# A change to a kernel

A Trainium2 kernel in raw Bass. Each change is traced through the code before it is run; then its result is given, and at the end why.

## The inputs

From the reference program:

~~~python
kernel_name = 'mk_hybrid_d1_jaxref_r8_0af0e0'
~~~

The reference program's inputs, by name, type and shape:

~~~text
L0_attn_a_x: float32 [2, 2048, 128]
L0_attn_a_w_a: float32 [128, 128]
L0_attn_a_w_x: float32 [128, 128]
L0_attn_a_w_out: float32 [128, 64]
L0_attn_a_mat_v_real: float32 [64, 64]
L0_attn_a_mat_v_imag: float32 [64, 64]
L0_attn_a_last_hidden_real: float32 [64]
L0_attn_a_last_hidden_imag: float32 [64]
L0_attn_b_W_qkv: float32 [384, 128]
L0_attn_b_W_out: float32 [128, 128]
L0_ffn_norm_weight: float32 [128]
L0_ffn_router_weight: float32 [16, 128]
L0_ffn_router_bias: float32 [16]
L0_ffn_fc1_weight: float32 [16, 512, 128]
L0_ffn_fc1_bias: float32 [16, 512]
L0_ffn_fc2_weight: float32 [16, 128, 512]
L0_ffn_fc2_bias: float32 [16, 128]
~~~

## The kernel

This version passes the check below. Parts that the changes do not touch are left out, as marked.

~~~python
from contextlib import ExitStack
import concourse.bass as bass
from concourse import mybir
F32 = mybir.dt.float32
BF16 = mybir.dt.bfloat16
F16 = mybir.dt.float16
I32 = mybir.dt.int32
U32 = mybir.dt.uint32
ALU = mybir.AluOpType
ACT = mybir.ActivationFunctionType
AX = mybir.AxisListType
P = 128
EPS = 1e-5
class Count:
    def __init__(self, engine, sem):
        self.engine, self.sem, self.n = engine, sem, 0
    def did(self, instruction):
        instruction.then_inc(self.sem, 1)
        self.n += 1
    def settle(self):
        self.engine.wait_ge(self.sem, self.n)
    def step(self, instruction):
        self.did(instruction)
        self.settle()
def build(nc, x, wa, wx, wo, vr, vi, vrT, viT, h0r, h0i, wqkvT, woutT, nw, rwT, rb, f1T, f1b, f2T, f2b, out):
    NB, LT, D = x.shape
    INNER = vr.shape[0]
    NTOK = NB * LT
    NT = NTOK // P
    TPG = 4
    NG = NT // TPG
    GW = TPG * P
    NK = LT // GW
    LEVELS = LT.bit_length() - 1
    NE = rwT.shape[1]
    NF = f1T.shape[2]
    FT = NF // P
    CAP = NTOK // NE
    TW = D + NE
    NCH = P // NE
    FIRST = 4
    tab = [nc.dram_tensor(f"tab{f}", [NTOK, TW], F32).ap() for f in range(2)]
    acc = [nc.dram_tensor(f"acc{i}", [NTOK, D], F32).ap() for i in range(2)]
    outf = out.rearrange("b t d -> (b t) d")
    cntd = [nc.dram_tensor(f"cntd{f}", [P, GW], F32).ap() for f in range(2)]
    with ExitStack() as ctx:
        def sb(name, shape, dt=F32):
            return ctx.enter_context(nc.sbuf_tensor(name, shape, dt))
        def sem(name):
            return ctx.enter_context(nc.semaphore(name))
        ps = ctx.enter_context(nc.psum_tensor("ps", [P, 8, GW], F32))
        xs = sb("xs", [P, NT, D])
# ... lines 53 to 55 left out
        ident = sb("ident", [P, P])
        ones = sb("ones", [P, P])
        bst = sb("bst", [P, NT, 6])
# ... lines 59 to 62 left out
        VV = sb("VV", [INNER, 4, INNER])
        RT = sb("RT", [P, P])
        Rm = sb("Rm", [P, P])
        XX = sb("XX", [P, 2, P])
        Zm = sb("Zm", [P, P])
        BD = sb("BD", [P, 3, P])
# ... lines 69 to 71 left out
        def carve(n):
            off[0] += n
            return arena[:, off[0] - n:off[0]]
        av = carve(2 * LT).rearrange("p (c t) -> p c t", c=2)
        lev = carve(2 * LT).rearrange("p (c t) -> p c t", c=2)
        SS = carve(2 * LT).rearrange("p (c t) -> p c t", c=2)
        cI = SS[:, 0, 0:10 * P].rearrange("p (i d) -> p i d", i=10)
        XN = [[lev[:, 0, 1024:1536], lev[:, 0, 0:512], SS[:, 0, 1280:1792], SS[:, 1, 768:1280]],
              [lev[:, 1, 1024:1536], lev[:, 1, 0:512], SS[:, 1, 256:768], SS[:, 1, 1280:1792]]]
        XN = [[tiles.rearrange("p (t d) -> p t d", d=D) for tiles in row] for row in XN]
        PX = SS[:, 1, 0:2 * P].rearrange("p (i d) -> p i d", i=2)
        XC = carve(2 * (LT + 1)).rearrange("p (c t) -> p c t", c=2)
# ... lines 84 to 88 left out
        xrows = xs[:, :, :].rearrange("p (b j) d -> p b j d", b=NB)
        MB = tbf[:, 3600:3600 + 3 * 2 * D].rearrange("p (i b d) -> p i b d", i=3, b=NB)
# ... lines 91 to 102 left out
        same = sb("same", [P, P], F16)
        before = sb("before", [P, P], F16)
# ... lines 105 to 118 left out
        L = carve(GW)
# ... lines 120 to 131 left out
        RX = 8
        AHEAD = (RX - 1, RX - 2)
        XE = carve(RX * 2 * TW).rearrange("p (r h w) -> p r h w", r=RX, h=2)
# ... lines 135 to 142 left out
        HD = 8
        NH = D // HD
# ... lines 145 to 148 left out
        HW = GW // 2
# ... lines 150 to 152 left out
        VR = carve(HD * GW).rearrange("p (i t) -> p i t", i=HD)
# ... lines 154 to 160 left out
        RS = tbf[:, HD * GW:(HD + 1) * GW]
        QS = tbf[:, 0:HD * GW].rearrange("p (i t) -> p i t", i=HD)
        wb_in = sem("wb_in")
        ND = 7
        NORMED = (0, NG, NG + ND, 2 * NG + ND)
# ... lines 166 to 173 left out
        BY_POOL = (2, 4, 6, 7)
        def even_slot(i):
            return 2 + BY_POOL.index(i) if i in BY_POOL else sum(j not in BY_POOL for j in range(i)) % 2
        kn = ps[:, 3, :]
        def sums_of(r):
            return slice(HW * r + 1, HW * r + HW + 1)
        def last_of(r):
            return slice(HW * r + HW, HW * r + HW + 1)
        def sums_for(j, r):
            a = ring[:, j, HW * r:HW * r + HW + 1]
            return bass.AP(a.tensor, a.offset, [list(a.ap[0]), [1, HW], [1, 2]])
        def by_pairs(v):
            return v.rearrange("p (m t) -> p m t", t=2)
# ... lines 187 to 200 left out
        HALF_NG = NG // 2
# ... lines 202 to 207 left out
        NR = 32
        BITS = 10
        SPLIT = NR - 2
        DCOL = 5 * GW // 8
        NCOUNT = NR + 2
# ... lines 213 to 222 left out
        u_ready, u_used, s_ready = sem("u_ready"), sem("u_used"), sem("s_ready")
        lev_ready, raw_ready = sem("lev_ready"), sem("raw_ready")
        ao_ready, x1_ready = sem("ao_ready"), sem("x1_ready")
        PAIRS = (3.9,) * 8 + (3.4, 2.2)
        SLOPES = (3.9, 3.4, 2.2)
        N_PAIR, N_LAST = len(PAIRS), 2
        UNITS = [(i, part) for i in range(N_PAIR) for part in ("form", "square", "apply")]
        UNITS += [(i, part) for i in range(N_PAIR, N_PAIR + N_LAST) for part in ("form", "apply")]
        AT_ROOT, AT_FIRST, AT_STEP = 8, 12, 6
        BY_BLOCK = 2
        TOP = 6
        NTOP = LT >> TOP
        STRIDES = [1 << j for j in range(NTOP.bit_length() - 1)]
# ... lines 236 to 241 left out
        def level_done(lv):
            return (NK - 1) * BY_BLOCK + lv
        U_CHUNKS = [(0, GW // 2), (GW // 2, GW // 2)] + [(k * GW, GW) for k in range(1, NK)]
        block = ctx.enter_context(nc.Block())
        NSP = 3
        NACT = 3
        def store_gates(queue, f, q):
            queue.wait_ge(tab_ready, f + 1)
            queue.dma_start(tab[f][q * 1024:(q + 1) * 1024, D:TW].rearrange("(t p) w -> p t w", p=P), tb[:, 8 * q:8 * q + 8, D:TW]
                            ).then_inc(tab_stored, 16)
        def spread_counts(queue, f, c, done):
            queue.dma_start(csg[c * NE:(c + 1) * NE, :].rearrange("q (e t) -> q e t", e=NE),
                            cntd[f][c * NE:(c + 1) * NE, :].rearrange("e (q t) -> q e t", q=NE)).then_inc(done, 16)
        def load_x(queue, g):
            b, k = divmod(g, NK)
            queue.dma_start(xs[:, g * TPG:(g + 1) * TPG, :],
                            x[b, k * GW:(k + 1) * GW, :].rearrange("(t p) d -> p t d", p=P)).then_inc(x_in[g], 16)
        @block.sync
        def _(sp):
# ... lines 261 to 266 left out
            for b in range(NB):
                sp.dma_start(XC[64 * b:64 * b + 64, 0, 0:1], h0r).then_inc(h0_in, 16)
                sp.dma_start(XC[64 * b:64 * b + 64, 1, 0:1], h0i).then_inc(h0_in, 16)
            for i in range(4):
                sp.dma_start(VV[:, i, :], vr if i < 2 else vi).then_inc(wo_in, 16)
            sp.wait_ge(consts, 2)
            for b in range(NB):
                sp.dma_start(MB[64 * b:64 * b + 64, 2, b, :], wo).then_inc(wo_in, 16)
            sp.dma_start(nwc[:, :], nw).then_inc(fb_in, 16)
            sp.dma_start(b1[:, :, :], f1b).then_inc(fb_in, 16)
# ... lines 277 to 290 left out
            def feed(f):
                sp.wait_ge(x1_ready if f == 0 else x3_ready, NG)
                sp.dma_start(b2[:, :, :], f2b.partition_broadcast(P)).then_inc(b2_in, 16)
                for g in range(NG):
                    sp.dma_start((outf if f else acc[0])[g * GW:(g + 1) * GW, :].rearrange("(t p) w -> p t w", p=P),
                                 xs[:, g * TPG:(g + 1) * TPG, :]).then_inc(base_in, 16)
                sp.wait_ge(normed, NORMED[1 + 2 * f] + ND)
                sp.wait_ge(normed_pool, (NG - ND) * (f + 1))
                for q in range(4):
                    sp.dma_start(tab[f][q * 1024:(q + 1) * 1024, 0:D].rearrange("(t p) w -> p t w", p=P), tb[:, 8 * q:8 * q + 8, 0:D]
                                 ).then_inc(tab_stored, 16)
                sp.wait_ge(cnt_ready, f + 1)
                sp.dma_start(cntd[f][:, :], cnt).then_inc(cnt_stored, 16)
                sp.wait_ge(cnt_stored, 16 * (f + 1))
                for c in range(NSP):
                    spread_counts(sp, f, c, seg_in)
                store_gates(sp, f, 0)
                store_gates(sp, f, 1)
                if f:
                    sp.wait_ge(base_in, 16 * NG * 2)
                    sp.wait_ge(out_scattered, 32 * NE)
                    return
                sp.wait_ge(scattered[0], 32 * NE // 2)
                for g in range(NG):
                    sp.dma_start(xs[:, g * TPG:(g + 1) * TPG, :], acc[0][g * GW:(g + 1) * GW, :].rearrange("(t p) w -> p t w", p=P)
                                 ).then_inc(acc_in[g], 16)
                sp.wait_ge(scattered[1], 32 * NE // 2)
                for g in range(NG):
                    sp.dma_start(acc1[:, g * TPG:(g + 1) * TPG, :], acc[1][g * GW:(g + 1) * GW, :].rearrange("(t p) w -> p t w", p=P)
                                 ).then_inc(acc_in[g], 16)
            feed(0)
            for n in range(NG):
                sp.wait_ge(v_kept, n + 1)
                for i in range(HD):
# ... lines 325 to 327 left out
                    rows = vT[e * NH:(e + 1) * NH, n % 2, :]
                    sp.dma_start(VR[:, i, :], rows.rearrange("h (a t) -> h a t", a=1).to_broadcast([NH, HD, GW])).then_inc(vr_in[i], 16)
            feed(1)
        @block.gpsimd
        def _(pool):
            G = Count(pool, gstep)
# ... lines 334 to 370 left out
            def level(even, odd, B, n):
                t1 = scratch[:, 0:2 * n].rearrange("p (c t) -> p c t", c=2)
                t2 = scratch[:, 2 * n:4 * n].rearrange("p (c t) -> p c t", c=2)
                G.did(pool.tensor_tensor(t1, odd[:, 0:1, :].to_broadcast([P, 2, n]), even, ALU.mult))
                G.step(pool.tensor_tensor(t2, odd[:, 1:2, :].to_broadcast([P, 2, n]), even, ALU.mult))
                G.did(pool.tensor_tensor(B[:, 0, :], t1[:, 0, :], t2[:, 1, :], ALU.subtract))
                pool.tensor_tensor(B[:, 1, :], t1[:, 1, :], t2[:, 0, :], ALU.add).then_inc(lev_ready, 1)
                G.settle()
            for k in range(NK):
# ... lines 380 to 383 left out
                A = av[:, :, k * GW:(k + 1) * GW]
                for i in range(BY_BLOCK):
                    n = GW >> (i + 1)
                    B = lev[:, :, lv_at[i + 1] + k * n:lv_at[i + 1] + (k + 1) * n]
                    level(A[:, :, 0::2], A[:, :, 1::2], B, n)
                    pool.wait_ge(lev_ready, k * BY_BLOCK + i + 1)
                    A = B
            for lv in range(BY_BLOCK + 1, TOP + 1):
                n = LT >> lv
                A = lev[:, :, lv_at[lv - 1]:lv_at[lv - 1] + 2 * n]
                level(A[:, :, 0::2], A[:, :, 1::2], lev[:, :, lv_at[lv]:lv_at[lv] + n], n)
                pool.wait_ge(lev_ready, level_done(lv))
            for j, d in enumerate(STRIDES[:-1]):
                A = over_top[j]
                level(A[:, :, d:NTOP - d], A[:, :, 2 * d:NTOP], over_top[j + 1][:, :, 2 * d:NTOP], NTOP - 2 * d)
                pool.wait_ge(lev_ready, level_done(TOP + j + 1))
            def feed(f):
                pool.wait_ge(zeroed, 16 * NG)
                pool.wait_ge(normed, NORMED[1 + 2 * f] + 1)
                pool.tensor_copy(ident16, ident[:, :]).then_inc(ident16_ready, 1)
                for g in range(ND, NG):
                    for j in range(g * TPG, (g + 1) * TPG):
# ... lines 406 to 425 left out
                def gather(s):
                    e, h = divmod(s, 2)
                    if s == 0:
                        pool.wait_ge(idx_ready, 2 * f + 1)
                    elif s == 2 * FIRST:
                        pool.wait_ge(idx_ready, 2 * f + 2)
                    if e >= RX and h == 0:
                        pool.wait_ge(y_ready, f * NE + e - RX + 1)
                    i = h * NE + e
                    pool.indirect_dma_start(out=XE[:, e % RX, h, :], out_offset=None, in_=tab[f],
                                            in_offset=bass.IndirectOffsetOnAxis(ap=idx[:, i:i + 1], axis=0)
                                            ).then_inc(xe_in[e % RX], 16)
# ... lines 438 to 465 left out
                if f:
                    return
                for g in range(1, NG, 2):
                    t = slice(g * TPG, (g + 1) * TPG)
                    pool.wait_ge(acc_in[g], 32)
                    pool.tensor_tensor(xs[:, t, :], xs[:, t, :], acc1[:, t, :], ALU.add).then_inc(x_ready_pool, 1)
            feed(0)
            for n in range(NG):
# ... lines 474 to 508 left out
        def _(act):
# ... lines 510 to 513 left out
            act.wait_ge(consts, 1)
            nc.scalar.activation(s_rt[:, 0:1], ident[:, 0:1], ACT.Sqrt)
            act.wait_ge(inv_in, 16 * 8)
            nc.scalar.activation(Zm[:, :], Rm[:, :], ACT.Square, accum_out=nrm[:, 0:1]).then_inc(nw_sq, 1)
            def root(run):
                act.wait_ge(vp_ready, run + 1)
                nc.scalar.activation(s_rt, s_vp, ACT.Sqrt).then_inc(root_ready, 1)
            def keep_xT(run, n, g):
                act.wait_ge(transposed, run * NG + n + 1)
                nc.scalar.activation(xT[:, g * GW:(g + 1) * GW], ps[:, 7, :], ACT.Copy).then_inc(xT_ready, 1)
# ... lines 524 to 544 left out
            def roots(k):
                act.wait_ge(mag_ready, k + 1)
                if k >= 1:
                    act.wait_ge(proj_used, k)
                nc.scalar.activation(rt2, mag, ACT.Sqrt).then_inc(rooted, 1)
            for b in range(NB):
                inverse(AT_FIRST - 1 + b)
                keep_xT(0, b, b * NK)
            for k in range(NK):
                at = AT_FIRST + AT_STEP * k
                if k >= 1:
                    roots(k - 1)
                for i, raw in enumerate((av[:, :, k * GW:(k + 1) * GW], XC[:, :, 1 + k * GW:1 + (k + 1) * GW])):
                    act.wait_ge(projected, 2 * k + i + 1)
                    nc.scalar.activation(raw, ps[:, 2 * i:2 * i + 2, :], ACT.Copy).then_inc(raw_ready, 1)
                    inverse(at + 2 * i + 1)
                    if k + 1 < NK:
                        keep_xT(0, 2 * (k + 1) + i, i * NK + k + 1)
                    act.wait_ge(raw_ready, 2 * k + i + 1)
                    last = nc.scalar.activation(sq[:, 2 * i:2 * i + 2, :], raw, ACT.Square)
                    if i == 1:
                        last.then_inc(squared, 1)
                    inverse(at + 2 * i + 2)
                inverse(at + 6)
            roots(NK - 1)
            inverse(len(UNITS))
            act.wait_ge(nw_newT, N_PAIR + N_LAST + 1)
            lo_, hi_ = slice(0, 64), slice(64, 128)
            for to, frm, scale in ((BD[lo_, 0, lo_], XX[lo_, 1, lo_], 1.0), (BD[hi_, 0, hi_], XX[hi_, 1, hi_], 1.0),
                                   (BD[lo_, 1, lo_], XX[lo_, 1, hi_], 1.0), (BD[hi_, 1, hi_], XX[hi_, 1, lo_], -1.0),
                                   (BD[lo_, 2, lo_], XX[lo_, 1, hi_], -1.0), (BD[hi_, 2, hi_], XX[hi_, 1, lo_], 1.0)):
                last = nc.scalar.activation(to, frm, ACT.Copy, scale=scale)
            last.then_inc(bd_ready, 1)
            act.wait_ge(mt_prod, 1)
            for b, r in enumerate((lo_, hi_)):
                nc.scalar.activation(MB[r, 0, b, :], ps[r, 7, 0:D], ACT.Copy)
                last = nc.scalar.activation(MB[r, 1, b, :], ps[r, 7, D:2 * D], ACT.Copy, scale=-1.0)
            last.then_inc(mt_ready, 1)
            for n in range(2 * NK):
                act.wait_ge(ao_ready, n + 1)
                nc.scalar.activation(xrows[:, :, 2 * n:2 * n + 2, :], ps[:, n, :].rearrange("p (t b d) -> p b t d", t=2, b=NB),
                                     ACT.Copy).then_inc(x1_ready, 1)
            def feed(f):
                run = 1 + 2 * f
                root(run)
                act.wait_ge(fb_in, 16 * (2 + NCH))
                for n in range(NG):
                    act.wait_ge(transposed, run * NG + n + 1)
                    nc.scalar.activation(xT[:, n * GW:(n + 1) * GW], ps[:, 6 + n % 2, :], ACT.Copy, scale=nwc[:, 0:1]
                                         ).then_inc(xT_ready, 1)
                act.wait_ge(exp_in, f + 1)
                nc.scalar.activation(exs, exs, ACT.Exp).then_inc(exped, 1)
                act.wait_ge(even_ready, f + 1)
                with act.Fori(0, SPLIT, BITS) as r:
                    for j in range(BITS):
                        act.wait_ge(cand_ready, r + (j + 1 + f * NR))
                        with nc.allow_low_precision(reason="sums of signs up to 256 are exact"):
                            nc.scalar.activation(eq[:, DCOL:GW], even[:, DCOL:GW], ACT.Sign, bias=tk[:, 0:1], scale=-1.0,
                                                 accum_out=sg[:, 0:1]).then_inc(signed, 1)
                if f == 0:
                    act.wait_ge(wb_in, 32)
                    act.wait_ge(consts, 4)
                    nc.scalar.activation(WV.rearrange("p (e h) -> p e h", e=HD), wqkv[:, 2, :].rearrange("p (h e) -> p e h", h=NH), ACT.Copy)
                    nc.scalar.activation(spread_heads.rearrange("p (e h) -> p e h", e=HD),
                                         sel[:, 0:1, 0:NH].to_broadcast([P, HD, NH]), ACT.Copy).then_inc(wv_ready, 1)
                act.wait_ge(cnt_stored, 16 * (f + 1))
                for c in range(NSP, NSP + NACT):
                    spread_counts(act, f, c, seg_in_act)
                store_gates(act, f, 2)
                store_gates(act, f, 3)
                act.wait_ge(seg_diff, f + 1)
                nc.scalar.activation(cd16.rearrange("p (e t) -> p e t", e=NE)[:, :, 0:31],
                                     ps[:, 3, :].rearrange("p (e t) -> p e t", e=NE)[:, :, 0:31], ACT.Copy).then_inc(cd_ready, 1)
                for e in range(NE):
                    n = f * NE + e
                    act.wait_ge(h_prod, n + 1)
                    if n >= 2:
                        act.wait_ge(y_prod, n - 1)
                    for t in range(FT):
                        last = nc.scalar.activation(hT[:, e % 2, t, :],
                                                    ps[:, 2 * (e % 2) + t // 2, (t % 2) * CAP:(t % 2 + 1) * CAP],
                                                    ACT.Gelu, bias=b1[:, e, t:t + 1])
                    last.then_inc(h_ready, 1)
            feed(0)
            root(2)
            def norm(n):
                if n >= 2:
                    act.wait_ge(transposed, 2 * NG + n - 1)
                for t in range(TPG):
                    j = n * TPG + t
                    last = nc.scalar.activation(stage[:, (n % 2) * TPG + t, :], xs[:, j, :], ACT.Identity,
                                                scale=s_r[:, j:j + 1], bias=s_d[:, j:j + 1])
                last.then_inc(normed, 1)
            act.wait_ge(shift_ready, 1)
            def exp_min(prod, bank, ex, ready, neg, exped, n):
                act.wait_ge(prod, n + 1)
                if n >= 1:
                    act.wait_ge(ready, n)
                nc.scalar.activation(ex, ps[:, bank, :], ACT.Relu, scale=-1.0).then_inc(neg, 1)
                act.wait_ge(neg, n + 1)
                nc.scalar.activation(ex, ex, ACT.Exp, scale=-1.0).then_inc(exped, 1)
            def spread(n):
                act.wait_ge(rden_ready, n + 1)
                if n >= 2:
                    act.wait_ge(rep_prod, n - 1)
                nc.scalar.activation(rd[:, n % 2, :, :, :],
                                     rden.rearrange("p (t a h) -> p t a h", t=TPG, a=1).to_broadcast([P, TPG, HD, NH]), ACT.Copy
                                     ).then_inc(rd_ready, 1)
            def keep_spread(n):
                act.wait_ge(rep_prod, n + 1)
                if n >= 1:
                    act.wait_ge(on_ready, n)
                nc.scalar.activation(RS, ps[:, 7, :], ACT.Copy).then_inc(rs_ready, 1)
            def keep_v(n):
                act.wait_ge(v_prod, n + 1)
                if n >= 2:
                    act.wait_ge(state_ready, (n - 1) * HD)
                    act.wait_ge(own_ready, n - 1)
                nc.scalar.activation(vT[:, n % 2, :], ps[:, 2, :], ACT.Copy).then_inc(v_kept, 1)
            def keep_k_even(n):
                act.wait_ge(k_ready, n + 1)
                if n >= 2:
                    act.wait_ge(kv_even_ready, len(BY_POOL) * (n - 1))
                    act.wait_ge(z_ready, n - 1)
                nc.scalar.activation(k_even[:, n % 2, :], kn[:, 0::2], ACT.Copy).then_inc(k_even_ready, 1)
# ... lines 670 to 688 left out
        def _(pe):
            pe.wait_ge(consts, 1)
            def transposes(run, n, tiles):
                if run % 2 and n >= ND:
                    pe.wait_ge(normed_pool, (run // 2) * (NG - ND) + n - ND + 1)
                else:
                    pe.wait_ge(normed, NORMED[run] + n + 1)
                bank = 6 + n % 2 if run else 7
                if run * NG + n >= (2 if run else 1):
                    pe.wait_ge(xT_ready, run * NG + n - (1 if run else 0))
                for t in range(TPG):
                    last = nc.tensor.transpose(ps[:, bank, t * P:(t + 1) * P], tiles(t), ident[:, :])
                last.then_inc(transposed, 1)
            pe.wait_ge(nw_sq, 1)
# ... lines 703 to 705 left out
            def inverse(upto):
                while done[0] < min(upto, len(UNITS)):
# ... lines 708 to 710 left out
                    if part == "form":
                        nc.tensor.matmul(ps[:, 6, 0:P], ident[:, :], cI[:, c if pair else 9, :], start=True, stop=False)
                        pe.wait_ge(nw_new, i + 1)
                        nc.tensor.matmul(ps[:, 6, 0:P], RT[:, :], XX[:, 0, :], start=False, stop=True).then_inc(nw_Y, 1)
                    elif part == "square":
                        pe.wait_ge(nw_newT, i + 1)
                        nc.tensor.matmul(ps[:, 4, 0:P], ident[:, :], cI[:, 3 + c, :], start=True, stop=False, skip_group_check=True)
                        nc.tensor.matmul(ps[:, 4, P:2 * P], cI[:, 6 + c, :], XX[:, 1, :], start=False, stop=False,
                                         skip_group_check=True)
                        pe.wait_ge(nw_Z, i + 1)
                        nc.tensor.matmul(ps[:, 4, 0:P], Zm[:, :], Zm[:, :], start=False, stop=False, skip_group_check=True)
                        nc.tensor.matmul(ps[:, 4, P:2 * P], Zm[:, :], XX[:, 1, :], start=False, stop=True,
                                         skip_group_check=True).then_inc(nw_mid, 1)
                    else:
                        if pair:
# ... lines 726 to 733 left out
                    done[0] += 1
            for b in range(NB):
                inverse(AT_FIRST - 1 + b)
                transposes(0, b, lambda t: XN[b][0][:, t, :])
            pe.wait_ge(wab_in, 32)
            for k in range(NK):
                at = AT_FIRST + AT_STEP * k
                pe.wait_ge(xT_ready, 2 * k + 2)
                for i in range(2):
                    if k >= 1:
                        pe.wait_ge(raw_ready, 2 * (k - 1) + i + 1)
                    for q in (2 * i, 2 * i + 1):
                        for b in range(NB):
                            last = nc.tensor.matmul(ps[64 * b:64 * b + 64, q, :], waT[:, q, :],
                                                    xT[:, (b * NK + k) * GW:(b * NK + k + 1) * GW], start=True, stop=True)
                    last.then_inc(projected, 1)
                    inverse(at + 2 * i + 1)
                    if k + 1 < NK:
                        transposes(0, 2 * (k + 1) + i, lambda t: XN[i][k + 1][:, t, :])
                    inverse(at + 2 * i + 2)
                inverse(at + 6)
            pe.wait_ge(wo_in, 16 * (2 + 4))
            pe.wait_ge(xT_ready, NG)
            nc.tensor.matmul(ps[:, 7, 0:D], VV[:, 0:2, :].rearrange("p a b -> p (a b)"), MB[0:64, 2, 0, :], start=True, stop=True)
            nc.tensor.matmul(ps[:, 7, D:2 * D], VV[:, 2:4, :].rearrange("p a b -> p (a b)"), MB[0:64, 2, 0, :],
                             start=True, stop=True).then_inc(mt_prod, 1)
            inverse(len(UNITS))
            pe.wait_ge(bd_ready, 1)
            pe.wait_ge(h0_in, 16 * 4)
            for c, (t0, w) in enumerate(U_CHUNKS):
                bank = 4 + 2 * (c % 2)
                if c == 1:
                    pe.wait_ge(mt_ready, 1)
                if c >= 2:
                    pe.wait_ge(u_used, c - 1)
                pe.wait_ge(proj_used, (t0 + w - 1) // GW + 1)
                xr, xi = XC[:, 0, t0:t0 + w], XC[:, 1, t0:t0 + w]
                nc.tensor.matmul(ps[:, bank, 0:w], BD[:, 0, :], xr, start=True, stop=False)
                nc.tensor.matmul(ps[:, bank, 0:w], BD[:, 2, :], xi, start=False, stop=True)
                nc.tensor.matmul(ps[:, bank + 1, 0:w], BD[:, 1, :], xr, start=True, stop=False)
                nc.tensor.matmul(ps[:, bank + 1, 0:w], BD[:, 0, :], xi, start=False, stop=True).then_inc(u_ready, 1)
            pe.wait_ge(u_used, len(U_CHUNKS))
            pe.wait_ge(raw_ready, 2 * NK)
            def way_out(n, t, i, lhs):
                return nc.tensor.matmul(ps[:, n, t * 2 * D:(t + 1) * 2 * D], lhs, MB[:, i, :, :].rearrange("p b d -> p (b d)"),
                                        start=(i == 2 and t == 0), stop=(i == 1), skip_group_check=True)
            for n in range(2 * NK):
                for t in range(2):
                    at = (2 * n + t) * P + 1
                    way_out(n, t, 2, XC[:, 0, at:at + P])
                    nc.tensor.matmul(ps[:, n, t * 2 * D:(t + 1) * 2 * D], ident[:, :], xrows[:, :, 2 * n + t, :],
                                     start=False, stop=False, skip_group_check=True)
            for n in range(2 * NK):
                pe.wait_ge(s_ready, n // 2 + 1)
                for t in range(2):
                    at = (2 * n + t) * P
                    for i in range(2):
                        last = way_out(n, t, i, SS[:, i, at:at + P])
                last.then_inc(ao_ready, 1)
            def feed(f):
                run = 1 + 2 * f
                for n in range(NG):
                    transposes(run, n, lambda t: tb[:, n * TPG + t, 0:D])
                pe.wait_ge(router_in, 32)
                pe.wait_ge(xT_ready, run * NG + NG)
                for i in range(2):
                    for c in range(4):
                        g = 2 * c + i
                        last = nc.tensor.matmul(ps[32 * c:32 * c + 32, 0, :], rwp[:, i, :], xT[:, g * GW:(g + 1) * GW],
                                                start=(i == 0), stop=(i == 1), skip_group_check=True)
                last.then_inc(logit_prod, 1)
                pe.wait_ge(logit_ready, f + 1)
                for q in range(TPG):
                    last = nc.tensor.transpose(ps[:, 1, q * P:(q + 1) * P], L[:, q * P:(q + 1) * P], ident[:, :])
                last.then_inc(logit_T, 1)
                def total(k):
                    if k == 0:
                        pe.wait_ge(counted, f * NCOUNT + 1)
                    else:
                        pe.wait_ge(cand_ready, k + f * NR)
                    nc.tensor.matmul(ps[:, 2, 0:1], big[:, :], cf[:, 1:2], start=True, stop=False)
                    pe.wait_ge(counted, k + (f * NCOUNT + 1))
                    nc.tensor.matmul(ps[:, 2, 0:1], big[:, :], cf[:, 0:1], start=False, stop=True).then_inc(totalled, 1)
                def total_of_both(k):
                    pe.wait_ge(cand_ready, k + f * NR)
                    nc.tensor.matmul(ps[:, 2, 0:1], big[:, :], cf[:, 2:3], start=True, stop=False)
                    pe.wait_ge(counted, k + (f * NCOUNT + 1))
                    nc.tensor.matmul(ps[:, 2, 0:1], big[:, :], cf[:, 0:1], start=False, stop=False)
                    pe.wait_ge(signed, k + f * SPLIT)
                    nc.tensor.matmul(ps[:, 2, 0:1], half_less[:, :], sg[:, 0:1], start=False, stop=True).then_inc(totalled, 1)
# ... lines 824 to 853 left out
                def turn(e):
                    n = f * NE + e
                    pe.wait_ge(xe_in[e % RX], 32 * (f * NE // RX + e // RX + 1))
                    if n >= 2:
                        pe.wait_ge(xeT_ready, n - 1)
                    for h in range(2):
                        last = nc.tensor.transpose(ps[:, 4 + e % 2, h * P:(h + 1) * P],
                                                   XE[:, e % RX, h, 0:D], ident[:, :])
                    last.then_inc(xe_T, 1)
                turn(0)
# ... lines 864 to 888 left out
            def to_xT(m):
                pe.wait_ge(normed, NORMED[2] + m + 1)
                pe.wait_ge(x_ready, HALF_NG)
                pe.wait_ge(x_ready_pool, HALF_NG)
                if m >= 1:
                    pe.wait_ge(k_ready, m)
                for t in range(TPG):
                    last = nc.tensor.transpose(ps[:, 5, t * P:(t + 1) * P], stage[:, (m % 2) * TPG + t, :], ident[:, :])
                last.then_inc(transposed, 1)
            def project_q(m):
                pe.wait_ge(xT_ready, 2 * NG + m + 1)
                if m >= 1:
                    pe.wait_ge(q_ready, m)
                if m >= 2:
                    pe.wait_ge(rden_ready, m - 1)
                nc.tensor.matmul(ps[:, 6, :], wqkv[:, 0, :], xT[:, m * GW:(m + 1) * GW], start=True, stop=True).then_inc(q_prod, 1)
            def project_k(m):
                nc.tensor.matmul(ps[:, 5, :], wqkv[:, 1, :], xT[:, m * GW:(m + 1) * GW], start=True, stop=True).then_inc(k_prod, 1)
            def project_v(m):
                pe.wait_ge(xT_ready, 2 * NG + m + 1)
                if m == 0:
                    pe.wait_ge(wv_ready, 1)
                else:
                    pe.wait_ge(own_ready, m)
                nc.tensor.matmul(ps[:, 2, :], WV, xT[:, m * GW:(m + 1) * GW], start=True, stop=True).then_inc(v_prod, 1)
            def sum_own(n):
                pe.wait_ge(qk_ready, n + 1)
                pe.wait_ge(v_kept, n + 1)
                nc.tensor.matmul(ps[:, 2, 0:HW], spread_heads, qk[:, n % 2, :], start=True, stop=True).then_inc(own_sum, 1)
            def numerator_own(n):
                pe.wait_ge(own_ready, n + 1)
                nc.tensor.matmul(ps[:, 4, 0::2], ident[:, :], own[:, n % 2, :], start=False, stop=False, skip_group_check=True)
            def numerator(n, i):
                pe.wait_ge(qs_ready, n * HD + 4 * i + 4)
                if i == 0 and n >= 1:
                    pe.wait_ge(on_ready, n)
                for j in range(4):
                    last = nc.tensor.matmul(ps[32 * j:32 * j + 32, 4, :], sel[:, i, :], QS[:, 4 * i + j, :],
                                            start=(i == 0), stop=(i == 1), skip_group_check=True)
                last.then_inc(num_prod, 1)
            def denominator(n):
                pe.wait_ge(qz_ready, n + 1)
                if n + 1 < NG:
                    pe.wait_ge(q_ready, n + 2)
                for t in range(TPG):
                    last = nc.tensor.matmul(ps[:, 6, t * NH:(t + 1) * NH], Zc[:, n % 2, t * P:(t + 1) * P], sel[:, 0, 0:NH],
                                            start=True, stop=True)
                last.then_inc(den_prod, 1)
            def spread_reciprocals(n):
                pe.wait_ge(rd_ready, n + 1)
                if n >= 1:
                    pe.wait_ge(x3_ready, n)
                for t in range(TPG):
                    last = nc.tensor.matmul(ps[:, 7, t * P:(t + 1) * P], rd[:, n % 2, t, :, :].rearrange("p e h -> p (e h)"), ident[:, :], start=True, stop=True)
                last.then_inc(rep_prod, 1)
            def project_out(n):
                pe.wait_ge(on_ready, n + 1)
                for t in range(TPG):
                    last = nc.tensor.matmul(ps[:, 7, t * P:(t + 1) * P], On[:, n % 2, t * P:(t + 1) * P], wou[:, :],
                                            start=True, stop=True)
                last.then_inc(fin_prod, 1)
# ... lines 950 to 975 left out
        def _(dve):
            V = Count(dve, dstep)
            def tt(o, a, b, op):
                return nc.vector.tensor_tensor(o, a, b, op)
            def ts(o, a, s1, s2, op0, op1=None, **kw):
                if op1 is None:
                    return nc.vector.tensor_scalar(o, a, s1, s2, op0, **kw)
                return nc.vector.tensor_scalar(o, a, s1, s2, op0, op1, **kw)
            def stt(o, a, s, b, op0, op1, **kw):
                return nc.vector.scalar_tensor_tensor(o, a, s, b, op0, op1, **kw)
            def stats(g):
                for t in range(TPG):
                    V.did(nc.vector.bn_stats(bst[:, g * TPG + t, :], xs[:, g * TPG + t, :]))
            def scales(run, mul, eps):
                V.settle()
                V.did(tt(s_d, bst[:, :, 1], bst[:, :, 4], ALU.subtract))
                V.did(tt(s_w, bst[:, :, 2], bst[:, :, 5], ALU.add))
                V.step(tt(s_mean, bst[:, :, 1], bst[:, :, 4], ALU.add))
                V.did(nc.vector.tensor_scalar(s_mean, s_mean, 0.5, None, ALU.mult))
                V.step(tt(s_d, s_d, s_d, ALU.mult))
                V.step(nc.vector.scalar_tensor_tensor(s_w, s_d, P / 4.0, s_w, ALU.mult, ALU.add))
                nc.vector.tensor_scalar(s_vp, s_w, mul / P, eps, ALU.mult, ALU.add).then_inc(vp_ready, 1)
                dve.wait_ge(root_ready, run + 1)
                V.step(nc.vector.reciprocal(s_r, s_rt))
                V.step(tt(s_q, s_r, s_r, ALU.mult))
                V.step(tt(s_q, s_q, s_vp, ALU.mult))
                V.step(nc.vector.tensor_scalar(s_q, s_q, -0.5, 1.5, ALU.mult, ALU.add))
                V.step(tt(s_r, s_r, s_q, ALU.mult))
            def normalise(run, n, g, dst):
                for t in range(TPG):
                    j = g * TPG + t
                    last = nc.vector.tensor_scalar(dst(t), xs[:, j, :], s_mean[:, j:j + 1], s_r[:, j:j + 1],
                                                   ALU.subtract, ALU.mult)
                last.then_inc(normed, 1)
            dve.wait_ge(consts, 1)
            V.did(nc.vector.memset(BD[:, :, :], 0.0))
            for i, a in enumerate(SLOPES):
                for j, value in enumerate((2 / a, a - a * a / 4, a / 2)):
                    V.did(nc.vector.tensor_scalar(cI[:, 3 * j + i, :], ident[:, :], value, None, ALU.mult))
            V.did(nc.vector.tensor_scalar(cI[:, 9, :], ident[:, :], 2.0, None, ALU.mult))
            order = [b * NK + k for k in range(NK) for b in range(NB)]
            for g in order[:1]:
                dve.wait_ge(x_in[g], 16)
                stats(g)
            dve.wait_ge(inv_in, 16 * 8)
            dve.wait_ge(nw_sq, 1)
# ... lines 1022 to 1031 left out
            for g in order[1:]:
                dve.wait_ge(x_in[g], 16)
                stats(g)
            scales(0, 1.0, EPS)
            def norm_a(k):
                for b in range(NB):
                    normalise(0, 2 * k + b, b * NK + k, lambda t: XN[b][k][:, t, :])
            def coefficients(k):
# ... lines 1040 to 1048 left out
                X = XC[:, :, 1 + k * GW:1 + (k + 1) * GW]
                V.did(tt(X, X, rt2[:, 1:2, :].to_broadcast([P, 2, GW]), ALU.mult))
                V.step(tt(rec, rec, rt2[:, 0, :], ALU.mult))
                A = av[:, :, k * GW:(k + 1) * GW]
# ... lines 1053 to 1080 left out
            for c, (t0, w) in enumerate(U_CHUNKS):
                H = w // 2
                dve.wait_ge(u_ready, c + 1)
                dve.wait_ge(proj_used, (t0 + w - 1) // GW + 1)
                e, o = slice(t0, t0 + w, 2), slice(t0 + 1, t0 + w, 2)
                U = ps[:, 4 + 2 * (c % 2):6 + 2 * (c % 2), 0:w]
                times(av[:, 0:1, e], av[:, 1:2, e], H, U[:, :, 0::2], SS[:, :, e], False)
                v = mag[:, :, 0:H]
                tt(v, SS[:, :, e], U[:, :, 1::2], ALU.add).then_inc(u_used, 1)
                dve.wait_ge(u_used, c + 1)
                times(av[:, 0:1, o], av[:, 1:2, o], H, v, SS[:, :, o], False)
            for lv in range(1, TOP):
                s, n = 1 << lv, LT >> (lv + 1)
                dve.wait_ge(lev_ready, level_done(lv))
                A = lev[:, :, lv_at[lv]:lv_at[lv] + 2 * n]
                for c0 in range(0, n, GW):
                    w = min(GW, n - c0)
                    q = SS[:, :, s - 1 + c0 * 2 * s::2 * s][:, :, 0:w]
                    o = SS[:, :, 2 * s - 1 + c0 * 2 * s::2 * s][:, :, 0:w]
                    times(A[:, 0:1, 2 * c0 + 1::2][:, :, 0:w], A[:, 1:2, 2 * c0 + 1::2][:, :, 0:w], w, q, o, True)
            for j, d in enumerate(STRIDES):
                dve.wait_ge(lev_ready, level_done(TOP + j))
                w, s, A = NTOP - d, 1 << TOP, over_top[j]
                ends = SS[:, :, s - 1::s]
                times(A[:, 0:1, d:], A[:, 1:2, d:], w, ends[:, :, 0:w], ends[:, :, d:], True)
            for lv in range(TOP - 1, -1, -1):
                s, n = 1 << lv, (LT >> (lv + 1)) - 1
                A = lev[:, :, lv_at[lv]:lv_at[lv] + 2 * (n + 1)] if lv else av
                part = GW if lv else GW // 2
                for c0 in range(0, n, part):
                    w = min(part, n - c0)
                    q = SS[:, :, 2 * s - 1 + c0 * 2 * s::2 * s][:, :, 0:w]
                    o = SS[:, :, 3 * s - 1 + c0 * 2 * s::2 * s][:, :, 0:w]
                    times(A[:, 0:1, 2 * c0 + 2::2][:, :, 0:w], A[:, 1:2, 2 * c0 + 2::2][:, :, 0:w], w, q, o, True,
                          s_ready if lv == 0 else None, c0 // part + 1)
            for n in range(2 * NK):
                dve.wait_ge(x1_ready, n + 1)
                for j in (2 * n, 2 * n + 1, NT // 2 + 2 * n, NT // 2 + 2 * n + 1):
                    V.did(nc.vector.bn_stats(bst[:, j, :], xs[:, j, :]))
            def feed(f):
                run = 1 + 2 * f
                scales(run, 1.0 + EPS, EPS * EPS)
                dve.wait_ge(zeroed, 16 * NG)
                for g in range(ND):
                    normalise(run, g, g, lambda t: tb[:, g * TPG + t, 0:D])
                dve.wait_ge(logit_prod, f + 1)
                ts(L, ps[:, 0, :], rbc[:, 0:1], None, ALU.add).then_inc(logit_ready, 1)
                dve.wait_ge(logit_ready, f + 1)
                Lu, evenu = L.bitcast(U32), even.bitcast(U32)
                ts(evenu, Lu, 1, 1, ALU.logical_shift_right, ALU.logical_shift_left).then_inc(even_ready, 1)
                dve.wait_ge(logit_T, f + 1)
                lt = ps[:, 1, :].rearrange("p (t e) -> p t e", e=NE)
                ex = exs.rearrange("p (t e) -> p t e", e=NE)
                def over(v):
                    return v.rearrange("p (t e) -> p t e", e=1).to_broadcast([P, NT, NE])
                V.step(nc.vector.tensor_reduce(smx, lt, AX.X, ALU.max))
                tt(ex, lt, over(smx), ALU.subtract).then_inc(exp_in, 1)
                cand, neg, thr, lo, hi, hit, miss, pos = (tku[:, i:i + 1] for i in range(8))
                junk = gt
                base = f * NCOUNT
                ts(junk, L, 0.0, None, ALU.is_ge, ALU.add, accum_out=cf[:, 0:1]).then_inc(counted, 1)
                dve.wait_ge(totalled, base + 1)
                V.did(ts(pos, ps[:, 2, 0:1], 0.0, None, ALU.is_gt))
                V.step(ts(neg, ps[:, 2, 0:1], 0.0, None, ALU.is_lt))
                V.did(tt(pb[:, 0:SPLIT], bits[:, 0:SPLIT], pos.to_broadcast([P, SPLIT]), ALU.mult))
                V.did(tt(nb[:, 0:SPLIT], bits[:, 0:SPLIT], neg.to_broadcast([P, SPLIT]), ALU.mult))
# ... lines 1147 to 1151 left out
                def bit(r):
                    ts(junk[:, 0:DCOL], even[:, 0:DCOL], cand.bitcast(F32), None, ALU.is_gt, ALU.add, accum_out=cf[:, 0:1]
                       ).then_inc(counted, 1)
                    tt(hit, cand, pb[:, bass.ds(r, 1)], ALU.bitwise_xor).then_inc(both_ready, 1)
                    tt(miss, cand, nb[:, bass.ds(r, 1)], ALU.bitwise_xor).then_inc(both_ready, 1)
                    dve.wait_ge(both_ready, r * 2 + (f * 2 * SPLIT + 2))
                    dve.wait_ge(totalled, r + (base + 2))
                    ts(cand.bitcast(F32), ps[:, 2, 0:1], miss.bitcast(F32), hit.bitcast(F32), ALU.max, ALU.min).then_inc(cand_ready, 1)
                    dve.wait_ge(cand_ready, r + (f * NR + 2))
# ... lines 1161 to 1169 left out
                T = thr.bitcast(F32)
# ... lines 1171 to 1200 left out
                def onehots(e0, e1):
                    for e in range(e0, e1):
                        last = ts(G16[:, e, :], srow[:, :], csg[:, 32 * e + 31:32 * e + 32], None, ALU.is_lt)
                    return last
                def slots(part, bank, e0, e1):
                    ne = e1 - e0
# ... lines 1207 to 1226 left out
                def keep_xe(e):
                    n = f * NE + e
                    dve.wait_ge(xe_T, n + 1)
                    if n >= 2:
                        dve.wait_ge(h_prod, n - 1)
                    ts(xeT[:, e % 2, :], ps[:, 4 + e % 2, 0:CAP], nwc[:, 0:1], None, ALU.mult
                       ).then_inc(xeT_ready, 1)
                keep_xe(0)
                keep_xe(1)
                for e in range(NE):
# ... lines 1237 to 1240 left out
                    if n >= 2:
                        if f and e >= 2:
                            dve.wait_ge(out_scattered, 32 * (e - 1))
                        else:
# ... lines 1245 to 1251 left out
                if f:
                    return
                for g in range(NG):
                    t = slice(g * TPG, (g + 1) * TPG)
                    if g % 2:
                        dve.wait_ge(x_ready_pool, g // 2 + 1)
                    else:
                        dve.wait_ge(acc_in[g], 32)
                        tt(xs[:, t, :], xs[:, t, :], acc1[:, t, :], ALU.add).then_inc(x_ready, 1)
                        dve.wait_ge(x_ready, g // 2 + 1)
                    stats(g)
            feed(0)
            scales(2, 1.0, EPS)
# ... lines 1265 to 1268 left out
            def take_q(n):
                dve.wait_ge(q_exp, n + 1)
                if n >= 2:
                    dve.wait_ge(qs_ready, HD * (n - 1))
                stt(qn[:, n % 2, :], ps[:, 6, :], 0.0, exq, ALU.max, ALU.add).then_inc(q_ready, 1)
            def take_k(n):
                dve.wait_ge(k_exp, n + 1)
                if n >= 1:
                    dve.wait_ge(kv_ready, products(n * HD - 1))
                stt(kn, ps[:, 5, :], 0.0, exk, ALU.max, ALU.add).then_inc(k_ready, 1)
# ... lines 1279 to 1292 left out
            def times_k(u):
                n, i = divmod(u, HD)
                dve.wait_ge(vr_in[i], 16 * (n + 1))
                if u >= 2:
                    dve.wait_ge(state_ready, u - 1)
                if i not in BY_POOL:
                    tt(kv_even[:, even_slot(i), :], kn[:, 0::2], VR[:, i, 0::2], ALU.mult).then_inc(kv_ready, 1)
                tt(ps[:, 0, u % 2 * HW:(u % 2 + 1) * HW], kn[:, 1::2], VR[:, i, 1::2], ALU.mult).then_inc(kv_ready, 1)
            def products(u):
                n, i = divmod(u, HD)
                return n * (2 * HD - len(BY_POOL)) + sum(1 if j in BY_POOL else 2 for j in range(i + 1))
            def running_sum(u):
                n, i = divmod(u, HD)
                dve.wait_ge(kv_ready, products(u))
                if i in BY_POOL:
                    dve.wait_ge(kv_even_ready, n * len(BY_POOL) + BY_POOL.index(i) + 1)
                if n >= 1:
                    dve.wait_ge(qs_ready, u - HD + 1)
                if n % NK:
                    dve.wait_ge(state_ready, u - HD + 1)
                nc.vector.tensor_tensor_scan(ring[:, i, sums_of(n % 2)], kv_even[:, even_slot(i), :], ps[:, 0, u % 2 * HW:(u % 2 + 1) * HW],
                                             ring[:, i, last_of(1 - n % 2)] if n % NK else 0.0, ALU.add, ALU.add).then_inc(state_ready, 1)
            def times_v(n):
                dve.wait_ge(own_sum, n + 1)
                if n >= 2:
                    dve.wait_ge(num_prod, 2 * (n - 1))
                tt(own[:, n % 2, :], ps[:, 2, 0:HW], vT[:, n % 2, 0::2], ALU.mult).then_inc(own_ready, 1)
            def take_den(n):
                dve.wait_ge(den_prod, n + 1)
                if n >= 1:
                    dve.wait_ge(rd_ready, n)
                V.step(ts(rden, ps[:, 6, 0:TPG * NH], 1e-6 * HD ** 0.5, None, ALU.max))
                nc.vector.reciprocal(rden, rden).then_inc(rden_ready, 1)
            def divide(n):
                dve.wait_ge(num_prod, 2 * (n + 1))
                dve.wait_ge(rs_ready, n + 1)
                if n >= 2:
                    dve.wait_ge(fin_prod, n - 1)
                tt(On[:, n % 2, :], ps[:, 4, :], RS, ALU.mult).then_inc(on_ready, 1)
            def add_out(n):
                dve.wait_ge(fin_prod, n + 1)
                row = xs[:, n * TPG:(n + 1) * TPG, :].rearrange("p t d -> p (t d)")
                tt(row, row, ps[:, 7, :], ALU.add).then_inc(x3_ready, 1)
                dve.wait_ge(x3_ready, n + 1)
                stats(n)
# ... lines 1338 to 1364 left out
def kernel(**inputs):
# ... lines 1366 to 1370 left out
    E, F, _ = i["ffn_fc1_weight"].shape
# ... lines 1372 to 1390 left out
    args = {k: nc.dram_tensor(f"in_{k}", v.shape, mybir.dt.from_np(v.dtype), kind="ExternalInput").ap() for k, v in arrays.items()}
    args["out"] = nc.dram_tensor("out_0", arrays["x"].shape, F32, kind="ExternalOutput").ap()
# ... lines 1393 to 1396 left out
~~~

## The check

Each version is built for the chip and then run in the instruction-level simulator with its race detector on. The run must end, and the outputs must be finite and agree with the reference within bounds. A version can fail by a data race, a semaphore race, a deadlock, NaN or inf, wrong values, a read of memory that it has not written, or a refusal by the build. The simulator fills memory that was never written with NaN and refuses most reads of bytes that still belong to an earlier tile.

## Change 1, to the kernel above

~~~diff
--- before.py
+++ after.py
@@ -775,8 +775,11 @@
             pe.wait_ge(u_used, len(U_CHUNKS))
             pe.wait_ge(raw_ready, 2 * NK)
             def way_out(n, t, i, lhs):
-                return nc.tensor.matmul(ps[:, n, t * 2 * D:(t + 1) * 2 * D], lhs, MB[:, i, :, :].rearrange("p b d -> p (b d)"),
-                                        start=(i == 2 and t == 0), stop=(i == 1), skip_group_check=True)
+                for b in range(NB):
+                    rows, at = slice(64 * b, 64 * b + 64), (2 * t + b) * D
+                    last = nc.tensor.matmul(ps[:, n, at:at + D], lhs[rows, :], MB[rows, i, b, :],
+                                            start=(i == 2 and t == 0 and b == 0), stop=(i == 1), skip_group_check=True)
+                return last
             for n in range(2 * NK):
                 for t in range(2):
                     at = (2 * n + t) * P + 1
~~~

### Trace

1. There is one hunk, in the tensor queue's `way_out`. One matmul contracting 128 partitions and writing 2*D columns becomes a loop over `b`: two matmuls of 64 partitions (`rows`) and D columns each, into `ps[:, n, at:at + D]`. `start` gains `b == 0`, and the last instruction is returned. Banks `n` = 0..7 and operands XC, SS and MB are touched. No semaphore changes.

2. Shapes. `transposes` puts each [P, D] tile into a P-column block whose result fills all partitions of `xT`, so D = 128. Blocks at `64 * b` give NB = 2. `at = (2 * t + b) * D` gives 0 and 128 for t = 0, 256 and 384 for t = 1. The bank holds 512 fp32 columns, so the last write ends at 512. The old slices 0:256 and 256:512 are covered exactly. A local `at` and `rows` inside the function do not disturb the caller's `at`.

3. Do the halves compute the same sum? MB's block b is filled on partitions 64b: `MB[64 * b:64 * b + 64, 2, b, :]` by DMA, and `MB[r, 0, b, :]`, `MB[r, 1, b, :]` by the scalar queue. The old full contraction gave separate batches only if off-diagonal blocks were zero; their fill is not printed. The new form reads just the written diagonal blocks, so it needs no zeros. The value agrees.

4. Are the operands ready? Index 2 is behind `pe.wait_ge(wo_in, 16 * (2 + 4))`; indices 0 and 1 behind `pe.wait_ge(mt_ready, 1)` at c == 1. XC is behind `proj_used` and `h0_in`; SS behind `s_ready` at `n // 2 + 1`. Sub-slices of these are covered by the same waits. Stationary and moving operands start at the same partition, 0 or 64, both legal row positions.

5. Does the changed `start` lose a partial sum? For n = 0: t = 0, b = 0 starts and clears the bank's bits in all four quadrants, as 128 output partitions are written. b = 1 at column 128 finds clear bits and overwrites. The identity matmul adds onto columns 0:256. For t = 1 both halves find clear bits, then identity adds. In the second loop i = 0 and 1 add everywhere. In issue order the arithmetic is right for n = 0, 4 and 7 alike; repeating `stop=True` on both halves has no effect on the data.

6. Is issue order enough inside the array? Before the change every `way_out` and identity matmul used 128 contraction rows, one full-height tile. Now b = 0 contracts partitions 0..63 and b = 1 contracts 64..127. These are different row groups of the array. The Trainium skill on TensorE says that matmuls at non-conflicting row groups run concurrently, with starts about 4 ns apart.

7. Where do the two write? For n = 0, t = 0: b = 0 writes partitions 0..127, bank 0, columns 0:128; b = 1 writes partitions 0..127, bank 0, columns 128:256. Columns are disjoint, but bank and quadrants are the same. The Trainium skill on PSUM states that different row tiles cannot access one PSUM bank at the same time, that software must synchronise them, and that such writes raise `PSUM_COLLISION` even at disjoint columns, from 4 fp32 columns up. Here there are 128.

8. Does anything separate the pair? The loop body contains just the matmul: no wait and no increment lies between b = 0 and b = 1. Completion in program order does not stop overlapping streams. In the second loop the sequence i = 0 b 0, i = 0 b 1, i = 1 b 0, i = 1 b 1 alternates row tiles with nothing between, followed by `last.then_inc(ao_ready, 1)`. The identity matmul in the first loop does not separate the halves within a t.

9. Do other row-tiled pairs show a guard? The `MB[0:64, 2, 0, :]` matmuls into bank 7 both use rows 0..63, one row tile. `numerator` and the projections split output partitions, which are column tiles and may share a bank. Neither closes the new overlap.

10. Forecast. Values, flags, bounds and operand readiness hold. The fault met first is the pair of row-tile writes into bank 0 at n = 0, t = 0, unordered in one bank and quadrant, repeated in all eight banks. It should be reported as a PSUM bank conflict; the remaining doubt is whether the detector models row tiles.

Verdict before the run: it fails with a data race (chance of passing: 27 in 100).

### Result

The version failed with a data race.

~~~text
PsumBankConflict: PSUM bank conflict (core 0): PE WRITE(ps) and the earlier PE WRITE(ps) both use PSUM bank 0, partitions 0-31, and nothing orders them: the earlier instruction is PE instruction #176 and engine PE is only synchronized with PE instructions through #175. PSUM collision: two Tensor Engine matmuls from different row tiles (stationary operands at SBUF partitions 0 and 64, tiling mode 64x128) write the same PSUM bank quadrant (partitions 0-127 and 0-127) without ordering. The PE array runs different row tiles of one tiling mode concurrently; on trn2 this is NRT error 1004 (PSUM_COLLISION) at 4 or more fp32 columns per matmul and silently wrong sums at 1-2 columns.
Prior Instruction I-2442 :  PE Matmult wait:S[raw_ready]>=8 out=[dt.float32@ps_set:[[4096, 128], [1, 128]]] in=[dt.float32@tb_set+4112:[[4608, 64], [1, 128]], dt.float32@arena_set+12289:[[18440, 64], [1, 128]]] start_tensor_calc=True stop_tensor_calc=False tile_size=(64, 128) tile_position=(0, 0) 
Current Instruction I-2443 :  PE Matmult out=[dt.float32@ps_set+128:[[4096, 128], [1, 128]]] in=[dt.float32@tb_set+299152:[[4608, 64], [1, 128]], dt.float32@arena_set+1192449:[[18440, 64], [1, 128]]] start_tensor_calc=False stop_tensor_calc=False tile_size=(64, 128) tile_position=(64, 0) 
~~~

## Trying a fix

Steps 6 to 8 found this fault: instructions #175 and #176 are `b == 0` and `b == 1`, stationary partitions 0 and 64, bank 0. The repair tried here supplies a completion wait at every row-tile turn within a bank, in both loops, while keeping the split.

~~~diff
--- before.py
+++ after.py
@@ -222,4 +222,5 @@
         projected, squared, mag_ready, rooted, proj_used = (sem(s) for s in ("projected", "squared", "mag_ready", "rooted", "proj_used"))
         u_ready, u_used, s_ready = sem("u_ready"), sem("u_used"), sem("s_ready")
+        way_rows = sem("way_rows")
         lev_ready, raw_ready = sem("lev_ready"), sem("raw_ready")
         ao_ready, x1_ready = sem("ao_ready"), sem("x1_ready")
@@ -775,4 +776,5 @@
             pe.wait_ge(u_used, len(U_CHUNKS))
             pe.wait_ge(raw_ready, 2 * NK)
+            row_turn = Count(pe, way_rows)
             def way_out(n, t, i, lhs):
                 for b in range(NB):
@@ -780,4 +782,6 @@
                     last = nc.tensor.matmul(ps[:, n, at:at + D], lhs[rows, :], MB[rows, i, b, :],
                                             start=(i == 2 and t == 0 and b == 0), stop=(i == 1), skip_group_check=True)
+                    if not (i == 1 and t == 1 and b == NB - 1):
+                        row_turn.step(last)
                 return last
             for n in range(2 * NK):
~~~

Each half-height matmul now completes before the next one into its bank. Only a bank's last one is unstepped; it keeps `ao_ready`, and the next writes another bank. The count reaches 32 + 56 = 88, with every increment waited for. Risks are the extra semaphore, since the number in use is not fully printed, and the identity matmul next to half-height ones, which has another tiling mode and keeps queue order. Neither seems likely to fail. Chance of passing: 87 in 100.

The patched version passed the check.

The patched version passed, so the waits from `row_turn` order the half-height matmuls in each bank; it was not run on a chip. The cause misreads "the earlier instruction is PE instruction #176": #176 is the `b == 0` matmul, and #175 is the last one ordered. The patch cures the fault and keeps the split. It gives up the overlap of the two row tiles within a bank, and its wait at each bank's end in the first loop comes earlier than that order needs.

## Why change 1 failed

The deciding rule stands in the message and on the Trainium skill's PSUM page: two row tiles of one tiling mode need an order between their writes to one bank and quadrant, even in disjoint columns. In the old kernel every `way_out` matmul contracted all 128 partitions, a single row tile, so no pair existed. A chip would be harmed: the PSUM page measured error 1004 at 4 or more columns per matmul, and here there are 128.

The trace in hindsight. The forecast before the first run was right; steps 6 to 8 decided it. Step 7 credits the PSUM page with a measured collision of row tiles at disjoint columns; the measurement there that names disjoint columns is of two different engines. The page's rule for row tiles takes in the whole bank, and the reported pair writes columns 0:128 and 128:256, so the step's conclusion holds. Step 10's doubt, whether the detector models row tiles, is settled: the message names the tiling mode and both positions. Step 3 left the off-diagonal fill of `MB` open, and the new form does not need it. The failing run stopped at the first pair, so it did not test the arithmetic of step 5; the patched version keeps that arithmetic, and its outputs passed the check.

To carry over. When a matmul is split along its contraction partitions, check which PSUM bank and quadrants each row tile writes: on trn2 two row tiles of one tiling mode must not write one bank quadrant unordered, even in disjoint columns.
